# A change to a kernel

A Trainium2 kernel in raw Bass. Each change is traced through the code before it is run; then its result is given, and at the end why.

## The inputs

The reference program's inputs, by name, type and shape:

~~~text
x: float32 [2, 2048, 512]
ctx_1024: float32 [2, 77, 512]
g_xattn: float32 [1]
g_ffn: float32 [1]
L0_xattn_w_q: float32 [512, 512]
L0_xattn_w_k: float32 [512, 512]
L0_xattn_w_v: float32 [512, 512]
L0_xattn_w_o: float32 [512, 512]
L0_ffn_W_fc: float32 [2048, 512]
L0_ffn_ln_w: float32 [2048]
L0_ffn_ln_b: float32 [2048]
L0_ffn_W_proj: float32 [512, 2048]
~~~

## The kernel

This version passes the check below. Parts that the changes do not touch are left out, as marked.

~~~python
import concourse.bass as bass
from concourse import mybir
from contextlib import ExitStack
P = 128
B, T, D = 2, 2048, 512
S = 77
NH, HD = 16, 32
HF = 2048
DB = D // P
HB = HF // P
NP = T // P
HS = NH * S
# ... lines 13 to 15 left out
NCHUNK = 16
CW = 2 * HF * D // P // NCHUNK
GT = 4
NG = 2 * NP // GT
AHEAD = 3
# ... lines 21 to 37 left out
def build(nc, x, ctx_t, wq_t, wk_t, wv_t, wo_t, w_ffn, lnw, lnb, gates, out):
    f32, f16, bf16 = mybir.dt.float32, mybir.dt.float16, mybir.dt.bfloat16
# ... lines 40 to 42 left out
    ds = bass.ds
    x_v = x.rearrange("b (i p) d -> p i b d", p=P)
    out_v = out.rearrange("b (i p) d -> p i b d", p=P)
    blocks = "(k p) n -> p k n"
    keep = ExitStack()
# ... lines 48 to 55 stand in the diff
        wt = sb(keep, "wt", [P, NCHUNK, CW], f16)
        wfc = wt[:, 0:8, :].rearrange("p (k a) n -> p k (a n)", k=DB)
        wpr = wt[:, 8:16, :].rearrange("p k (a n) -> p (k a) n", a=2)
        ident = sb(keep, "ident", [P, P])
        ones = sb(keep, "ones", [P, P])
# ... lines 61 to 67 left out
        xn = sb(keep, "xn", [P, 2, D])
        st = sb(keep, "st", [P, 2, 6])
        mv = sb(keep, "mv", [P, 2, 2])
        ve = sb(keep, "ve", [P, 2])
        rs = sb(keep, "rs", [P, 2])
        less_mean = sb(keep, "less_mean", [P, 2])
        shift = sb(keep, "shift", [P, 2])
        NT = 2 * NP
        xs_tiles = xs[:].rearrange("p i s d -> p (i s) d")
        g_xn = sb(keep, "g_xn", [P, GT, D])
        g_st = sb(keep, "g_st", [P, GT, 6])
        g_mv = sb(keep, "g_mv", [P, GT, 2])
        g_ve = sb(keep, "g_ve", [P, GT])
        g_xt = sb(keep, "g_xt", [P, 2, DB, GT * P], f16)
        g_rs = sb(keep, "g_rs", [P, GT])
        aseq, ve_ready, rs_ready, xn_ready, shift_ready = (sem("a_" + n) for n in (
# ... lines 84 to 91 stand in the diff
            last.then_inc(aseq, 1)
            nc.vector.wait_ge(aseq, 2 * i + 1)
            nc.vector.memset(pad[:], 0.0)
            for s in range(2):
                last = nc.vector.bn_aggr(mv[:, s, :], st[:, s, :])
            last.then_inc(aseq, 1)
            if for_pool:
                return
            nc.vector.wait_ge(aseq, 2 * i + 2)
            nc.vector.tensor_scalar(ve[:], mv[:, :, 1], LN_EPS, X_SCALE ** -2, ALU.add, ALU.mult).then_inc(ve_ready, 1)
        def scale_x(i):
            nc.vector.wait_ge(rs_ready, i + 1)
            for s in range(2):
                nc.vector.tensor_scalar(xn[:, s, :], xs[:, ds(i, 1), s, :].rearrange("p a n -> p (a n)"),
                                        mv[:, s, 0:1], rs[:, s:s + 1], ALU.subtract, ALU.mult).then_inc(xn_ready, 1)
        def norm_group(g, tiles=range(GT), rest=True):
            for tt in tiles:
                last = nc.vector.bn_stats(g_st[:, tt, :], xs_tiles[:, ds(GT * g + tt, 1), :].rearrange("p a n -> p (a n)"))
# ... lines 110 to 124 stand in the diff
        wsc = sb(keep, "wsc", [P, HB])
        parts = sb(keep, "parts", [P, HB, 6], bf16)
        rest = sb(keep, "rest", [P, 2, HB])
        neg_half = sb(keep, "neg_half", [P, 8])
        ones_h = sb(keep, "ones_h", [P, 1], f16)
        att = ExitStack()
        with att:
            wq = sb(att, "wq", [P, 2, DB, D], f16)
# ... lines 133 to 146 stand in the diff
                "x_in", "xt_product", "xt_hi", "xt_ready", "q_product", "q_hi", "q_ready", "scores_product"))
            ax_hi, ax_lo = sem("a_x_hi"), sem("a_x_lo")
            ax_turned = [sem("a_x_turned0"), sem("a_x_turned1")]
            wraw = wt[:].rearrange("p k n -> p (k n)").bitcast(f32).rearrange("p (w k n) -> p w k n", w=4, k=DB)
            wq_r, wk_r, wv_r, wo_r = (wraw[:, n] for n in range(4))
            def transpose_x(i, s, to):
                nc.tensor.wait_ge(xn_ready, 2 * i + s + 1)
# ... lines 154 to 156 left out
            def project_q(i, half, par, to, turned=False):
                if turned:
                    for s in range(2):
                        nc.tensor.wait_ge(ax_turned[s], 16 * i - 16)
                else:
                    nc.tensor.wait_ge(xt_ready, 2 * i + 2)
# ... lines 163 to 184 left out
            def x_high(i, s, bank_):
                nc.scalar.wait_ge(xt_prod, 2 * i + s + 1)
                nc.scalar.copy(xts[i][:, 0, :, s * P:(s + 1) * P],
                               bank_[:, :].rearrange("p (k n) -> p k n", k=DB)).then_inc(xt_hi, 1)
            def x_low(i, s, bank_):
                nc.vector.wait_ge(xt_hi, 2 * i + s + 1)
                nc.vector.tensor_tensor(xts[i][:, 1, :, s * P:(s + 1) * P], bank_[:, :].rearrange("p (k n) -> p k n", k=DB),
                                        xts[i][:, 0, :, s * P:(s + 1) * P], ALU.subtract).then_inc(xt_ready, 1)
            def q_high(i, half, par, bank_):
                nc.scalar.wait_ge(q_prod, 2 * i + half + 1)
                nc.scalar.mul(qs[par][:, 0, 2 * half:2 * half + 2, :],
                              bank_[:, :].rearrange("p (t n) -> p t n", t=2), Q_SHIFT).then_inc(q_hi, 1)
            def q_low(i, half, par, bank_):
                nc.vector.wait_ge(q_hi, 2 * i + half + 1)
                nc.vector.scalar_tensor_tensor(qs[par][:, 1, 2 * half:2 * half + 2, :].rearrange("p t n -> p (t n)"),
                                               bank_[:, :], Q_SHIFT,
                                               qs[par][:, 0, 2 * half:2 * half + 2, :].rearrange("p t n -> p (t n)"),
                                               ALU.mult, ALU.subtract).then_inc(q_ready, 1)
            def scale_x_on_act(i, s):
# ... lines 204 to 211 stand in the diff
            with tmp:
                cx = sb(tmp, "cx", [P, DB, 2 * S])
                vs = sb(tmp, "vs", [P, 2, 2, NH, VW], f16)
                spread = sb(tmp, "spread", [P, 3, NJ * P], f16)
# ... lines 216 to 227 left out
                s_wq, s_wo, s_wk, s_wv, s_cx, s_small, s_x0 = (sem(n) for n in (
                    "wq_loaded", "wo_loaded", "wk_loaded", "wv_loaded", "ctx_loaded", "small_loaded", "x0_loaded"))
                (ident_made, spread_zero, spread_made, kd_zero, vs_zero, vs_ones, max_q, max_o, max_k, max_v,
                 k_prod, v_prod, rows_prod, rows_read_a, rows_read_v, qseq, oseq, kseq, vseq, pseq, sc_q, sc_k, sc_v,
                 mx_zero, wq_hi, wq_split, k_scaled, kd_hi, kd_lo, vs_hi, vs_lo, th_done, mx_row, top_found, top_spread) = (
                    sem("s_" + n) for n in (
# ... lines 234 to 246 left out
                with nc.Block() as block:
                    @block.sync
                    def _(sp):
                        sp.dma_start(cx[:], ctx_t.rearrange(blocks, p=P)).then_inc(s_cx, 16)
                        sp.dma_start(wk_r, wk_t.rearrange(blocks, p=P)).then_inc(s_wk, 16)
                        sp.dma_start(wq_r, wq_t.rearrange(blocks, p=P)).then_inc(s_wq, 16)
                        sp.dma_start(xs[:, 0], x_v[:, 0]).then_inc(s_x0, 16)
                        sp.dma_start(wv_r, wv_t.rearrange(blocks, p=P)).then_inc(s_wv, 16)
                        sp.dma_start(wo_r, wo_t.rearrange(blocks, p=P)).then_inc(s_wo, 16)
                        sp.dma_start(lnw_s[:], lnw).then_inc(s_small, 16)
                        sp.dma_start(lnb_s[:], lnb).then_inc(s_small, 16)
# ... lines 258 to 263 stand in the diff
                        g.memset(ident[:], 0.0)
                        g.memset(ones[:], 1.0)
                        g.memset(neg_half[:], -0.5)
# ... lines 267 to 274 left out
                        def rstd(i):
                            pool.wait_ge(ve_ready, i + 1)
                            g.tensor_tensor(rs[:], ve[:], neg_half[:, 0:2], ALU.pow).then_inc(rs_ready, 1)
# ... lines 278 to 293 left out
                    def _(pe):
                        mm = nc.tensor.matmul
# ... lines 296 to 349 left out
                    def _(act):
# ... lines 351 to 370 left out
                        a.activation(vs[0:S, 0, :, :, 0:HD], v_ps.rearrange("p b (h c) -> p b h c", c=HD), ACT.Copy,
                                     scale=sc[0:S, 4:5]).then_inc(vs_hi, 1)
# ... lines 373 to 381 left out
                    def _(dve):
# ... lines 383 to 450 left out
                        for n, (part, b, half) in enumerate(ROWS):
                            if n == 5:
                                dve.wait_ge(x_in, 16)
# ... lines 454 to 465 left out
            run = ExitStack()
            with run:
                pr = sb(run, "pr", [P, 2, NJ * P])
                mxs = sb(run, "mxs", [P, 2, NH])
                pt = sb(run, "pt", [P, 2, 2, NJ * P], f16)
                rc = sb(run, "rc", [P, 2, NH])
                o = sb(run, "o", [P, 2, D])
                ot = sb(run, "ot", [P, 2, 2, DB, P], f16)
# ... lines 474 to 491 stand in the diff
                 expd, pt_prod, pt_hi, pt_ready, pv_prod, rcp, normed, ot_prod, ot_hi, ot_ready, o_prod, x_done, x_added,
                 wo_hi, wo_lo, abs_done, asum_done, g_prod, tseq, thr_made, w_cmp, w_done, pr_zero) = (sem("a_" + n) for n in (
                    "maxima", "scores_shifted", "exp_done", "pt_product", "pt_hi", "pt_ready",
                    "pv_product", "rcp_done", "o_normed", "ot_product", "ot_hi", "ot_ready", "o_product", "x_done", "x_added",
                    "wo_hi", "wo_lo", "abs_done", "abs_sums_added", "gamma_product", "threshold_seq", "thresholds_made", "w_compared", "w_done", "pr_zeroed"))
                w_in, wf_in = ([sem(f"a_{n}{k}") for k in range(2)] for n in ("w_in", "wf_in"))
                with nc.Block() as block:
                    @block.sync
                    def _(sp):
                        def load_x(i):
                            sp.dma_start(xs[:, i:i + 1], x_v[:, i:i + 1]).then_inc(x_in, 16)
                        def load_sum(c):
                            if c == 1:
                                sp.wait_ge(wo_lo, 1)
                            if c >= 2:
                                sp.wait_ge(abs_done, c - 1)
                            sp.dma_start(wf[:, 2 + c % 2], w_ffn[2 * c:2 * c + 2].rearrange("c p n -> p c n")).then_inc(wf_in[c % 2], 16)
                        def load_chunk(c):
                            if c >= 2:
                                sp.wait_ge(w_done, c - 1)
# ... lines 512 to 530 stand in the diff
                                sp.wait_ge(x_in, 16 * i + 48)
                                load_x(i + 5)
                            if i:
                                for c in range(sum(CHUNKS[0:i - 1]), sum(CHUNKS[0:i])):
# ... lines 535 to 539 left out
                    def _(pool):
                        g = nc.gpsimd
                        def rstd(i):
                            pool.wait_ge(aseq, 2 * i + 2)
                            pool.wait_ge(ax_hi, 2 * i - 4)
                            g.tensor_scalar(less_mean[:], mv[:, :, 0], -1.0, None, ALU.mult)
                            g.tensor_scalar(ve[:], mv[:, :, 1], LN_EPS, X_SCALE ** -2, ALU.add, ALU.mult).then_inc(ve_ready, 1)
                            pool.wait_ge(ve_ready, i + 1)
                            g.tensor_tensor(rs[:], ve[:], neg_half[:, 0:2], ALU.pow).then_inc(rs_ready, 1)
                            pool.wait_ge(rs_ready, i + 1)
                            g.tensor_tensor(shift[:], less_mean[:], rs[:], ALU.mult).then_inc(shift_ready, 1)
                        def x_low(i):
                            for s in range(2):
                                pool.wait_ge(ax_hi, 2 * i - 4 + s + 1)
                                g.tensor_tensor(axh[:, s, 1, :], xn[:, s, :], axh[:, s, 0, :], ALU.subtract).then_inc(ax_lo, 1)
                        def add_branch(n):
                            pool.wait_ge(x_done, n + 1)
# ... lines 557 to 567 stand in the diff
                            g.tensor_scalar(wb[:], wc[c % 2][:], thr[:, 1, w:w + 1], None, ALU.is_lt).then_inc(w_cmp, 1)
                            pool.wait_ge(w_cmp, c + 1)
                            g.tensor_tensor(wt[:, c, :], wt[:, c, :], wb[:], ALU.subtract).then_inc(w_done, 1)
                        def weight_pieces():
# ... lines 572 to 577 left out
                            g.tensor_tensor(rest[:, 1, :], lnb_s[:], parts[:, :, 3], ALU.subtract).then_inc(fseq, 1)
                            pool.wait_ge(fseq, 3)
                            g.tensor_copy(parts[:, :, 1], rest[:, 0, :])
                            g.tensor_copy(parts[:, :, 4], rest[:, 1, :]).then_inc(fseq, 1)
                            pool.wait_ge(fseq, 4)
                            g.tensor_tensor(parts[:, :, 2], rest[:, 0, :], parts[:, :, 1], ALU.subtract)
                            g.tensor_tensor(parts[:, :, 5], rest[:, 1, :], parts[:, :, 4], ALU.subtract).then_inc(pieces, 1)
                        pool.wait_ge(wo_hi, 1)
# ... lines 586 to 601 stand in the diff
                            if i >= 2:
                                add_branch(2 * i - 3)
                            for c in chunks[1:]:
# ... lines 605 to 610 left out
                    def _(pe):
                        mm = nc.tensor.matmul
# ... lines 613 to 645 left out
                        def project_o(n, s, to=O, products=range(3)):
                            pe.wait_ge(ot_ready, n + 1)
                            for m in products:
                                a, b = QKV_ORDER[m]
                                for k in range(DB):
                                    last = mm(to[:, :], ot[:, s, a, k, :], wo[:, b, k, :],
# ... lines 652 to 664 stand in the diff
                        def half(i, s, par, n=None, gamma=None):
                            n = 2 * i + s
                            known = n if isinstance(n, int) else 4
                            if known:
                                pe.wait_ge(shifted, n)
                                scores(i, s, par, sc_ps)
                            if gamma is not None:
                                pe.wait_ge(q_ready, n + 2)
                                gamma_sums(gamma)
                            if known == 3:
                                pe.wait_ge(wo_lo, 1)
                            if known >= 3:
                                project_o(n - 3, 1 - s)
                            if known >= 1:
                                transpose_p(n - 1, 1 - s)
                            pe.wait_ge(q_ready, n + 2)
                            if gamma is not None:
                                pe.wait_ge(thr_made, gamma + 1)
                            project_q(i + 1, s, 1 - par, Q, turned=(known >= 2))
                            if known >= 2:
                                transpose_o(n - 2, s)
                            if known >= 1:
                                weigh_v(n - 1, 1 - s)
                        def last_half(s):
                            n = NL - 1 + s
                            pe.wait_ge(shifted, n)
# ... lines 691 to 703 stand in the diff
                                    half(2 * m + PW + 1 + k, s, (PW + 1 + k) % 2)
                        for i in range(PW + 1 + 2 * TURNS, NP - 1):
                            half(i, 0, i % 2)
                            half(i, 1, i % 2)
                        last_half(0)
                        last_half(1)
# ... lines 710 to 717 stand in the diff
                        project_o(NL - 1, 0, products=(1, 2))
                        project_o(NL, 1, to=O_LAST)
                    @block.scalar
                    def _(act):
                        a = nc.scalar
                        def exp(n, s):
                            act.wait_ge(shifted, n + 1)
                            a.activation(pr[:, s, 0:HS], pr[:, s, 0:HS], ACT.Exp, scale=esc[:]).then_inc(expd, 1)
# ... lines 726 to 732 left out
                        def o_out(n, s, known):
                            act.wait_ge(o_prod, n + 1)
# ... lines 735 to 743 stand in the diff
                        def half(i, s, par, norm_ahead=True, sums=False):
                            n = 2 * i + s
                            known = n if isinstance(n, int) else 8
                            if known >= 3:
                                o_out(n - 3, 1 - s, known - 3)
                            if known >= 1:
                                p_high(n - 1, 1 - s)
                            exp(n, s)
                            q_high(i + 1, s, 1 - par, Q)
                            if known >= 2:
                                o_high(n - 2, s)
                            if norm_ahead:
                                scale_x_on_act(i + AHEAD, s)
                            if sums:
                                abs_sum(n)
                        def last_half(s):
                            n = NL - 1 + s
# ... lines 761 to 767 stand in the diff
                            a.copy(axh[:, s, 0, :], xn[:, s, :]).then_inc(ax_hi, 1)
                        for i in range(PW + 1):
                            half(i, 0, i % 2, sums=(i < PW))
                            half(i, 1, i % 2, sums=(i < PW))
                        with act.Fori(0, TURNS) as m:
                            for k in range(2):
# ... lines 774 to 789 stand in the diff
                        def shift_scores(tile, s, banks=sc_ps):
                            n = 2 * tile
                            grids = (banks[:, 0:1024].rearrange("p (k n) -> p k n", k=2)[:, :, 0:SIDE * S].rearrange(
# ... lines 793 to 803 left out
                            v.tensor_tensor(shifted_to[1], grids[1], tops[1].unsqueeze(2).broadcast_to([P, HPB, S]),
                                            ALU.subtract).then_inc(shifted, 1)
                        def p_low(n, s):
                            for c, (j0, j1) in enumerate(PT_BLOCKS):
                                dve.wait_ge(pt_hi, 3 * n + c + 1)
                                v.scalar_tensor_tensor(pt[:, s, 1, P * j0:P * j1], P_BANKS[c][:, 0:P * (j1 - j0)], P_SCALE,
                                                       pt[:, s, 0, P * j0:P * j1], ALU.mult, ALU.subtract).then_inc(pt_ready, 1)
# ... lines 811 to 818 left out
                        def o_low(n, s, at=O):
                            dve.wait_ge(ot_hi, n + 1)
                            v.scalar_tensor_tensor(ot[:, s, 1].rearrange("p k n -> p (k n)"), at[:, :], W_SCALE,
                                                   ot[:, s, 0].rearrange("p k n -> p (k n)"),
                                                   ALU.mult, ALU.subtract).then_inc(ot_ready, 1)
                        def add_branch(n, s, at):
# ... lines 825 to 834 stand in the diff
                        def thresholds(w):
                            dve.wait_ge(g_prod, w + 1)
                            v.tensor_scalar(thr[:, 0, w:w + 1], Q[:, 0:1], 1.0 / (HF * D), GAMMA_EPS, ALU.mult, ALU.add).then_inc(tseq, 1)
                            dve.wait_ge(tseq, 2 * w + 1)
                            v.tensor_scalar(thr[:, 1, w:w + 1], thr[:, 0, w:w + 1], -0.5, None, ALU.mult).then_inc(tseq, 1)
                            dve.wait_ge(tseq, 2 * w + 2)
# ... lines 841 to 849 stand in the diff
                                dve.wait_ge(aseq, 2 * j + 1)
                                v.memset(pad[:], 0.0)
                                for k in range(2):
                                    last = v.bn_aggr(mv[:, k, :], st[:, k, :])
                                last.then_inc(aseq, 1)
                        def half(i, s, par, stats, gamma=None):
                            n = 2 * i + s
                            known = n if isinstance(n, int) else 4
                            if gamma is not None:
                                add_sums(gamma)
# ... lines 860 to 866 stand in the diff
                            if known >= 2:
# ... lines 868 to 906 stand in the diff
                        o_low(NL, 1, at=OT_LAST)
                        norm_group(1, (2, 3))
                        add_branch(NL - 1, 0, O)
                        add_branch(NL, 1, O_LAST)
        ffn = ExitStack()
        with ffn:
            GR = 8
            NZ = 2
            DQ = HB // GT
            LEAD = 6
# ... lines 917 to 929 left out
            grs = sb(ffn, "grs", [P, GT])
            gr = sb(ffn, "gr", [P, GT])
            t1 = sb(ffn, "t1", [P, GT, D])
            s12_half = t1[:, 2:4, :].bitcast(f16).rearrange("p a (k n) -> p a k n", k=2)
# ... lines 934 to 948 stand in the diff
            stored = [sem("f_stored0"), sem("f_stored1")]
            last_stored = sem("f_last_stored")
# ... lines 951 to 954 left out
            with nc.Block() as block:
                @block.sync
                def _(sp):
                    def turn(g, tt):
                        n = GT * (g - 1) + tt + 1
                        if tt == 0 and g > 1:
                            sp.wait_ge(z_prod, HB * (g - 1))
                        sp.wait_ge(xh_ready, n)
                        sp.dma_start_transpose(g_xts[g % 2][:, 0, :, tt * P:(tt + 1) * P], xh[:, 0, tt % 2, :]).then_inc(x_turned[tt % 2], 16)
                        sp.wait_ge(xl_ready, n)
                        sp.dma_start_transpose(g_xts[g % 2][:, 1, :, tt * P:(tt + 1) * P], xh[:, 1, tt % 2, :]).then_inc(x_turned[tt % 2], 16)
                    def store(g, tt):
                        sp.wait_ge(ob_ready, GT * g + tt + 1)
# ... lines 968 to 975 left out
                    for tt in range(GT):
                        sp.wait_ge(ob_ready, GT * (NG - 1) + tt + 1)
                        sp.dma_start(out_v[:, NP - 2 + tt // 2:NP - 1 + tt // 2, tt % 2, :], t1[:, tt:tt + 1, :]).then_inc(last_stored, 16)
                    for k in range(2):
                        sp.wait_ge(stored[k], 16 * (NT - GT) // 2)
                    sp.wait_ge(last_stored, 16 * GT)
                @block.gpsimd
                def _(pool):
# ... lines 984 to 986 left out
                    g_.affine_select(out=pick[:, 0, :], in_=pick[:, 0, :], compare_op=ALU.is_ge, fill=0.0, base=2,
                                     pattern=[[0, P]], channel_multiplier=-1)
# ... lines 989 to 995 stand in the diff
                            pool.wait_ge(c_done, 1)
                            pool.wait_ge(g_xn_ready, GT * g + GT)
                        tile = xs_tiles[:, ds(GT * g + tt, 1), :].rearrange("p a n -> p (a n)")
                        g_.tensor_tensor(tile, tile, cb[:], ALU.add).then_inc(x_biased, 1)
                    def group(g, norm_ahead=True):
# ... lines 1001 to 1005 left out
                        pool.wait_ge(ge_ready, g + 1)
                        g_.tensor_tensor(grs[:], ge[:], neg_half[:, 0:GT], ALU.pow).then_inc(grs_ready, 1)
# ... lines 1008 to 1012 left out
                def _(pe):
                    mm = nc.tensor.matmul
# ... lines 1015 to 1033 left out
                    def token_sums(g, first):
# ... lines 1035 to 1044 left out
                        last.then_inc(st_prod, 1)
                    def column_sums():
                        pe.wait_ge(pieces, 1)
                        for h in range(HB):
                            last = mm(XB[0:6, :], parts[:, h, :], wpr[:, h, :], start=(h == 0), stop=(h == HB - 1))
                        last.then_inc(c6, 1)
                    def spread_sums():
                        pe.wait_ge(c6_out, 1)
                        pe.wait_ge(picked, 2)
                        mm(SB[:, :], pick[:, 0, :], colsum, start=True, stop=True)
# ... lines 1055 to 1068 stand in the diff
                            if h < HB:
                                up(g, par, h, first)
                            if first and n == 0:
# ... lines 1072 to 1078 left out
                def _(act):
                    a_ = nc.scalar
                    def x_high(g, tt, first):
                        act.wait_ge(g_xn_ready, GT * g + tt + 1)
                        if not (first and tt < 2):
                            act.wait_ge(x_turned[tt % 2], 16 * GT * (g - 1) + 32 * (tt // 2))
                        a_.copy(xh[:, 0, tt % 2, :], g_xn[:, tt, :]).then_inc(xh_ready, 1)
                    def gelu(g, h, first):
                        act.wait_ge(z_prod, HB * g + h + 1)
                        if not (first and h < GR):
                            act.wait_ge(s1_done, HB * g + h - GR + 1)
# ... lines 1090 to 1117 left out
                def _(dve):
                    v = nc.vector
                    def x_low(g, tt):
                        dve.wait_ge(xh_ready, GT * (g - 1) + tt + 1)
                        v.tensor_tensor(xh[:, 1, tt % 2, :], g_xn[:, tt, :], xh[:, 0, tt % 2, :], ALU.subtract).then_inc(xl_ready, 1)
# ... lines 1123 to 1254 left out
~~~

## The check

Each version is built for the chip and then run in the instruction-level simulator with its race detector on. The run must end, and the outputs must be finite and agree with the reference within bounds. A version can fail by a data race, a semaphore race, a deadlock, NaN or inf, wrong values, a read of memory that it has not written, or a refusal by the build. The simulator fills memory that was never written with NaN and refuses most reads of bytes that still belong to an earlier tile.

## Change 1, to the kernel above

~~~diff
--- before.py
+++ after.py
@@ -48,8 +48,6 @@
     with keep:
         def sb(stack, name, shape, dt=f32):
             return stack.enter_context(nc.sbuf_tensor(name, shape, dt))
-        def bank(stack, name, n=1):
-            return stack.enter_context(nc.psum_tensor(name, [P, n * 512], f32))
         def sem(name):
             return keep.enter_context(nc.semaphore(name))
         xs = sb(keep, "xs", [P, NP, 2, D])
@@ -84,8 +82,9 @@
             "ln_seq", "ve_ready", "rs_ready", "xn_ready", "shift_ready"))
         s_x1 = sem("x1_loaded")
         pieces, fseq = sem("f_pieces_made"), sem("f_dve_seq")
-        gseq, g_ve_ready, g_rs_ready, g_xn_ready, g_xt_prod, g_xt_hi, g_xt_ready = (sem("f_" + n) for n in (
-            "ln_seq", "ve_ready", "rs_ready", "xn_ready", "xt_product", "xt_hi", "xt_ready"))
+        gseq, g_ve_ready, g_rs_ready, g_xn_ready, z_prod = (sem("f_" + n) for n in (
+            "ln_seq", "ve_ready", "rs_ready", "xn_ready", "z_product"))
+        Z_BANKS = (6, 0)
         def norm_x(i, for_pool=False):
             for s in range(2):
                 last = nc.vector.bn_stats(st[:, s, :], xs[:, ds(i, 1), s, :].rearrange("p a n -> p (a n)"))
@@ -110,15 +109,15 @@
             if not rest:
                 return
             last.then_inc(gseq, 1)
-            nc.vector.wait_ge(gseq, 2 * g + 1)
+            nc.vector.wait_ge(gseq, 2 * g - 1)
             nc.vector.memset(pad[:], 0.0)
             for tt in range(GT):
                 last = nc.vector.bn_aggr(g_mv[:, tt, :], g_st[:, tt, :])
             last.then_inc(gseq, 1)
-            nc.vector.wait_ge(gseq, 2 * g + 2)
+            nc.vector.wait_ge(gseq, 2 * g)
             nc.vector.tensor_scalar(g_ve[:], g_mv[:, :, 1], LN_EPS, X_SCALE ** -2, ALU.add, ALU.mult).then_inc(g_ve_ready, 1)
         def scale_group(g, tiles=range(GT)):
-            nc.vector.wait_ge(g_rs_ready, g + 1)
+            nc.vector.wait_ge(g_rs_ready, g)
             for tt in tiles:
                 nc.vector.tensor_scalar(g_xn[:, tt, :], xs_tiles[:, ds(GT * g + tt, 1), :].rearrange("p a n -> p (a n)"),
                                         g_mv[:, tt, 0:1], g_rs[:, tt:tt + 1], ALU.subtract, ALU.mult).then_inc(g_xn_ready, 1)
@@ -133,14 +132,15 @@
             wo = sb(att, "wo", [P, 2, DB, D], f16)
             kd = sb(att, "kd", [P, 2, 2, HS], f16)
             vd = sb(att, "vd", [P, 2, 2, NJ, 3 * VW], f16)
-            lent = g_xt[:].rearrange("p a k n -> p (a k n)").rearrange("p (b a k n) -> p b a k n", b=2, a=2, k=DB)
-            xts = (lent[:, 0], sb(att, "xt", [P, 2, DB, 2 * P], f16)[:])
-            qs = (lent[:, 1], sb(att, "q", [P, 2, DB, 2 * P], f16)[:])
+            lent_x = g_xt[:, 0].rearrange("p k n -> p (k n)").rearrange("p (a k n) -> p a k n", a=2, k=DB)
+            lent_q = g_xn[:, 0:2].rearrange("p t n -> p (t n)").bitcast(f16).rearrange("p (a k n) -> p a k n", a=2, k=DB)
+            xts = (lent_x, sb(att, "xt", [P, 2, DB, 2 * P], f16)[:])
+            qs = (lent_q, sb(att, "q", [P, 2, DB, 2 * P], f16)[:])
             axh = sb(att, "axh", [P, 2, 2, D], f16)
             esc = sb(att, "esc", [P, 1])
             sc = sb(att, "sc", [P, 8])
             osc = sb(att, "osc", [P, 1])
-            psum = att.enter_context(nc.psum_tensor("psum", [P, 8 * 512], f32))
+            psum = keep.enter_context(nc.psum_tensor("psum", [P, 8 * 512], f32))
             sc_ps = psum[:, 0:3 * 512]
             T0, T1, T2, Q, O = (psum[:, 512 * n:512 * (n + 1)] for n in range(3, 8))
             x_in, xt_prod, xt_hi, xt_ready, q_prod, q_hi, q_ready, sc_prod = (sem("a_" + n) for n in (
@@ -204,8 +204,11 @@
                 nc.scalar.wait_ge(shift_ready, i - AHEAD + 1)
                 nc.scalar.wait_ge(ax_lo, 2 * i - 5 + s)
                 nc.scalar.wait_ge(ax_turned[s], 16 * i - 32)
-                tile = xs[:, ds(i, 1), s, :].rearrange("p a n -> p (a n)")
-                nc.scalar.activation(xn[:, s, :], tile, ACT.Identity, bias=shift[:, s:s + 1], scale=rs[:, s:s + 1])
+                again = isinstance(i, int) and i >= NP
+                tile = xs[:, ds(i - NP if again else i, 1), s, :].rearrange("p a n -> p (a n)")
+                full = nc.scalar.activation(xn[:, s, :], tile, ACT.Identity, bias=shift[:, s:s + 1], scale=rs[:, s:s + 1])
+                if again:
+                    full.then_inc(g_xn_ready, 1)
                 nc.scalar.activation(axh[:, s, 0, :], tile, ACT.Identity, bias=shift[:, s:s + 1],
                                      scale=rs[:, s:s + 1]).then_inc(ax_hi, 1)
             tmp = ExitStack()
@@ -258,6 +261,9 @@
                         sp.dma_start(gate[:], gates).then_inc(s_small, 16)
                         sp.dma_start(xs[:, 1], x_v[:, 1]).then_inc(s_x1, 16)
                         sp.dma_start(xs[:, 2], x_v[:, 2]).then_inc(x_in, 16)
+                        for i in (3, 4):
+                            sp.wait_ge(x_in, 16 * i - 32)
+                            sp.dma_start(xs[:, i], x_v[:, i]).then_inc(x_in, 16)
                     @block.gpsimd
                     def _(pool):
                         g = nc.gpsimd
@@ -474,18 +480,18 @@
                 wc = [sb(run, f"wc{k}", [P, CW]) for k in range(2)]
                 wf = wt[:].rearrange("p k n -> p (k n)").bitcast(f32).rearrange("p (k a n) -> p k a n", k=4, a=2)
                 asum = sb(run, "asum", [P, 8])
+                gelu_pad = sb(run, "gelu_pad", [P, 1])
                 asum2 = sb(run, "asum2", [P, 2])
                 PW = 4
                 wb = sb(run, "wb", [P, CW], f16)
                 branch = sb(run, "branch", [P, 2, D])
-                CHUNKS = (0, 0, 1, 1, 1, 2, 1, 1, 1, 2, 1, 1, 1, 2, 1, 0)
+                CHUNKS = (0, 0, 0, 1, 2, 1, 1, 2, 1, 1, 2, 1, 1, 2, 1, 0)
                 PT_BLOCKS = ((0, 4), (4, 8), (8, NJ))
                 P_BANKS = (T0, T1, T2)
                 V_BANKS = (T0, T1)
                 V_BOTH = psum[:, 3 * 512:5 * 512].rearrange("p (a c) -> p a c", a=2)[:, :, 0:8 * VW].rearrange(
                     "p a (h c) -> p a h c", h=8)
-                GROUP = (Q, Q, sc_ps[:, 0:512], sc_ps[:, 512:1024])
-                OT_LAST, O_LAST = Q, sc_ps[:, 1024:1536]
+                OT_LAST, O_LAST = sc_ps[:, 512:1024], sc_ps[:, 1024:1536]
                 NL = 2 * NP - 1
                 TURNS = 3
                 (maxd, shifted,
@@ -512,19 +518,20 @@
                             sp.dma_start(wc[c % 2][:], w_ffn[c:c + 1].rearrange("c p n -> p (c n)")).then_inc(w_in[c % 2], 16)
                         def turn_x(i, s):
                             sp.wait_ge(ax_lo, 2 * (i - 2) + s + 1)
-                            sp.wait_ge(q_prod, 2 * i - 2)
-                            sp.dma_start_transpose(xts[i % 2][:, :, :, s * P:(s + 1) * P].rearrange("p a k n -> p (a k) n"),
+                            if i < NP:
+                                sp.wait_ge(q_prod, 2 * i - 2)
+                                to = xts[i % 2][:, :, :, s * P:(s + 1) * P]
+                            else:
+                                sp.wait_ge(q_prod, 2 * NP)
+                                to = g_xt[:, :, :, (2 * (i - NP) + s) * P:(2 * (i - NP) + s + 1) * P]
+                            sp.dma_start_transpose(to.rearrange("p a k n -> p (a k) n"),
                                                    axh[:, s].rearrange("p a n -> p (a n)")).then_inc(ax_turned[s], 16)
-                        load_x(3)
                         load_sum(0)
                         load_chunk(0)
                         load_chunk(1)
-                        sp.wait_ge(x_in, 32)
-                        load_x(4)
                         for i in range(NP):
-                            if i + 2 < NP:
-                                turn_x(i + 2, 0)
-                                turn_x(i + 2, 1)
+                            turn_x(i + 2, 0)
+                            turn_x(i + 2, 1)
                             if i < PW:
                                 load_sum(2 * i + 1)
                             if i + 5 < NP:
@@ -557,11 +564,13 @@
                             tile = xs[:, n // 2, n % 2, :]
                             g.tensor_tensor(tile, tile, branch[:, n % 2, :], ALU.add).then_inc(x_added, 1)
                         def group_rstd(n):
-                            pool.wait_ge(g_ve_ready, n + 1)
+                            pool.wait_ge(g_ve_ready, n)
                             g.tensor_tensor(g_rs[:], g_ve[:], neg_half[:, 0:GT], ALU.pow).then_inc(g_rs_ready, 1)
                         def ternarize(c):
                             w = c // 8
                             pool.wait_ge(w_in[c % 2], 16 * (c // 2) + 16)
+                            if c % 8 == 0:
+                                pool.wait_ge(thr_made, w + 1)
                             g.tensor_scalar(wt[:, c, :], wc[c % 2][:], thr[:, 0, w:w + 1], None, ALU.is_gt)
                             if c:
                                 pool.wait_ge(w_done, c)
@@ -586,16 +595,11 @@
                         g.tensor_tensor(wo[:, 1].rearrange("p k n -> p (k n)"), wo_r.rearrange("p k n -> p (k n)"),
                                         wo[:, 0].rearrange("p k n -> p (k n)"), ALU.subtract).then_inc(wo_lo, 1)
                         for i in range(NP):
-                            if i + 2 < NP:
-                                x_low(i + 2)
+                            x_low(i + 2)
                             if i >= 2:
                                 add_branch(2 * i - 4)
-                            if i + AHEAD < NP:
+                            if i + AHEAD < NP + 2:
                                 rstd(i + AHEAD)
-                            if i in (PW // 2, PW):
-                                pool.wait_ge(thr_made, 2 * i // PW)
-                            if i == NP - 2:
-                                group_rstd(0)
                             chunks = range(sum(CHUNKS[0:i]), sum(CHUNKS[0:i + 1]))
                             for c in chunks[0:1]:
                                 ternarize(c)
@@ -652,13 +656,16 @@
                                               start=(m == 0 and k == 0), stop=(m == 2 and k == DB - 1))
                             if 2 in products:
                                 last.then_inc(o_prod, 1)
-                        def transpose_group(tt):
-                            pe.wait_ge(g_xn_ready, tt + 1)
-                            if tt == 1:
-                                pe.wait_ge(g_xt_ready, 1)
+                        def first_up(h):
+                            for s in range(2):
+                                pe.wait_ge(ax_turned[s], 16 * NP)
+                            pe.wait_ge(w_done, NCHUNK // 2)
+                            to = psum[:, 512 * Z_BANKS[h]:512 * (Z_BANKS[h] + 1)]
                             for k in range(DB):
-                                last = nc.tensor.transpose(GROUP[tt][:, k * P:(k + 1) * P], g_xn[:, tt, k * P:(k + 1) * P], ident[:])
-                            last.then_inc(g_xt_prod, 1)
+                                for a in range(2):
+                                    last = mm(to, wfc[:, k, h * P:(h + 1) * P], g_xt[:, a, k, :],
+                                              start=(k == 0 and a == 0), stop=(k == DB - 1 and a == 1))
+                            last.then_inc(z_prod, 1)
                         def gamma_sums(w):
                             pe.wait_ge(asum_done, w + 1)
                             mm(Q[:, 0:1], ones[:], asum2[:, w:w + 1], start=True, stop=True).then_inc(g_prod, 1)
@@ -691,13 +698,15 @@
                             scores(NP - 1, s, 1, sc_ps)
                             project_o(n - 3, 1 - s)
                             transpose_p(n - 1, 1 - s)
-                            transpose_group(s)
                             transpose_o(n - 2, s)
+                            if s:
+                                pe.wait_ge(q_ready, 2 * NP)
+                                first_up(0)
                             weigh_v(n - 1, 1 - s)
                         pe.wait_ge(pr_zero, 1)
                         for i in range(PW + 1):
-                            half(i, 0, i % 2, gamma={PW // 2: 0, PW: 1}.get(i))
-                            half(i, 1, i % 2)
+                            half(i, 0, i % 2)
+                            half(i, 1, i % 2, gamma={PW // 2: 0, PW: 1}.get(i))
                         with pe.Fori(0, TURNS) as m:
                             for k in range(2):
                                 for s in range(2):
@@ -710,8 +719,7 @@
                         project_o(NL - 2, 1)
                         transpose_p(NL, 1)
                         transpose_o(NL - 1, 0)
-                        transpose_group(2)
-                        transpose_group(3)
+                        first_up(1)
                         weigh_v(NL, 1)
                         project_o(NL - 1, 0, products=(0,))
                         transpose_o(NL, 1, to=OT_LAST)
@@ -735,9 +743,6 @@
                             if known >= 2:
                                 act.wait_ge(x_added, n - 1)
                             a.activation(branch[:, s, :], O[:, :], ACT.Copy, scale=osc[:]).then_inc(x_done, 1)
-                        def group_high(tt):
-                            act.wait_ge(g_xt_prod, tt + 1)
-                            a.copy(g_xt[:, 0, :, tt * P:(tt + 1) * P], GROUP[tt].rearrange("p (k n) -> p k n", k=DB)).then_inc(g_xt_hi, 1)
                         def abs_sum(c):
                             act.wait_ge(wf_in[c % 2], 16 * (c // 2) + 16)
                             a.activation(wf[:, 2 + c % 2], wf[:, 2 + c % 2], ACT.Abs, accum_out=asum[:, c:c + 1]).then_inc(abs_done, 1)
@@ -761,7 +766,6 @@
                             o_out(n - 3, 1 - s, n - 3)
                             p_high(n - 1, 1 - s)
                             exp(n, s)
-                            group_high(s)
                             o_high(n - 2, s)
                         a.copy(wo[:, 0], wo_r).then_inc(wo_hi, 1)
                         for s in range(2):
@@ -774,16 +778,15 @@
                                 for s in range(2):
                                     half(2 * m + PW + 1 + k, s, (PW + 1 + k) % 2)
                         for i in range(PW + 1 + 2 * TURNS, NP - 1):
-                            half(i, 0, i % 2, norm_ahead=(i + AHEAD < NP))
-                            half(i, 1, i % 2, norm_ahead=(i + AHEAD < NP))
+                            half(i, 0, i % 2, norm_ahead=(i + AHEAD < NP + 2))
+                            half(i, 1, i % 2, norm_ahead=(i + AHEAD < NP + 2))
                         last_half(0)
                         last_half(1)
                         o_out(NL - 2, 1, NL)
                         p_high(NL, 1)
                         o_high(NL - 1, 0)
-                        group_high(2)
-                        group_high(3)
                         o_high(NL, 1, at=OT_LAST)
+                        a.activation(gelu_pad[:], osc[:], ACT.Gelu)
                     @block.vector
                     def _(dve):
                         v = nc.vector
@@ -825,10 +828,6 @@
                             dve.wait_ge(o_prod, n + 1)
                             tile = xs[:, n // 2, s, :]
                             v.scalar_tensor_tensor(tile, at[:, :], osc[:], tile, ALU.mult, ALU.add).then_inc(x_done, 1)
-                        def group_low(tt):
-                            dve.wait_ge(g_xt_hi, tt + 1)
-                            v.tensor_tensor(g_xt[:, 1, :, tt * P:(tt + 1) * P], GROUP[tt].rearrange("p (k n) -> p k n", k=DB),
-                                            g_xt[:, 0, :, tt * P:(tt + 1) * P], ALU.subtract).then_inc(g_xt_ready, 1)
                         def add_sums(w):
                             dve.wait_ge(abs_done, PW * (w + 1))
                             v.tensor_reduce(asum2[:, w:w + 1], asum[:, PW * w:PW * (w + 1)], AX.X, ALU.add).then_inc(asum_done, 1)
@@ -841,9 +840,12 @@
                             v.tensor_scalar(thr[:, 0, w:w + 1], thr[:, 1, w:w + 1], -1.0, None, ALU.mult).then_inc(thr_made, 1)
                         def stats_ahead(i, s):
                             j = i + AHEAD
-                            if s == 0:
+                            again = isinstance(i, int) and j >= NP
+                            if again:
+                                dve.wait_ge(x_added, 2 * (j - NP) + s + 1)
+                            elif s == 0:
                                 dve.wait_ge(x_in, 16 * i + 32)
-                            last = v.bn_stats(st[:, s, :], xs[:, ds(j, 1), s, :].rearrange("p a n -> p (a n)"))
+                            last = v.bn_stats(st[:, s, :], xs[:, ds(j - NP if again else j, 1), s, :].rearrange("p a n -> p (a n)"))
                             if s:
                                 last.then_inc(aseq, 1)
                                 dve.wait_ge(shift_ready, i)
@@ -860,7 +862,12 @@
                             shift_scores(n, s)
                             if gamma is not None:
                                 thresholds(gamma)
-                            stats(i + 1, s)
+                            if not known:
+                                dve.wait_ge(x_in, 32)
+                                norm_x(AHEAD, for_pool=True)
+                                dve.wait_ge(aseq, 2 * AHEAD + 2)
+                            if stats:
+                                stats(i + 1, s)
                             if known >= 1:
                                 p_low(n - 1, 1 - s)
                             q_low(i + 1, s, 1 - par, Q)
@@ -868,39 +875,27 @@
                                 o_low(n - 2, s)
                             if known >= 1:
                                 norm_o(n - 1, 1 - s)
-                        def group_stats(i, s):
-                            if s == 0:
-                                dve.wait_ge(x_added, GT)
-                            norm_group(0, (2 * s, 2 * s + 1), rest=(s == 1))
-                        def group_scale(i, s):
-                            scale_group(0, (2 * s, 2 * s + 1))
-                        STATS = {NP - 4: lambda i, s: None, NP - 3: group_stats, NP - 2: group_scale}
                         def last_half(s):
                             n = NL - 1 + s
                             shift_scores(n, s)
                             p_low(n - 1, 1 - s)
-                            group_low(s)
                             o_low(n - 2, s)
                             norm_o(n - 1, 1 - s)
                         v.memset(pr[:, :, HS:NJ * P], 0.0).then_inc(pr_zero, 1)
-                        dve.wait_ge(x_in, 32)
-                        norm_x(AHEAD, for_pool=True)
                         for i in range(PW + 1):
-                            half(i, 0, i % 2, stats_ahead, gamma={PW // 2: 0, PW: 1}.get(i))
-                            half(i, 1, i % 2, stats_ahead)
+                            half(i, 0, i % 2, stats_ahead)
+                            half(i, 1, i % 2, stats_ahead, gamma={PW // 2: 0, PW: 1}.get(i))
                         with dve.Fori(0, TURNS) as m:
                             for k in range(2):
                                 for s in range(2):
                                     half(2 * m + PW + 1 + k, s, (PW + 1 + k) % 2, stats_ahead)
                         for i in range(PW + 1 + 2 * TURNS, NP - 1):
-                            half(i, 0, i % 2, STATS.get(i, stats_ahead))
-                            half(i, 1, i % 2, STATS.get(i, stats_ahead))
+                            half(i, 0, i % 2, stats_ahead if i < NP - 2 else None)
+                            half(i, 1, i % 2, stats_ahead if i < NP - 2 else None)
                         last_half(0)
                         last_half(1)
                         p_low(NL, 1)
                         o_low(NL - 1, 0)
-                        group_low(2)
-                        group_low(3)
                         norm_o(NL, 1)
                         dve.wait_ge(x_added, 2 * GT)
                         norm_group(1, (0, 1), rest=False)
@@ -934,15 +929,12 @@
             colsum = t1[0:6, 0, :]
             pick = t1[0:6, 1, 0:2 * P].rearrange("p (a n) -> p a n", a=2)
             ob = sb(ffn, "ob", [P, 2, D])
-            Z = [bank(ffn, f"Z{k}") for k in range(NZ)]
-            R = [bank(ffn, f"R{k}") for k in range(GT)]
-            XB = bank(ffn, "XB")
-            SB = bank(ffn, "SB")
+            Z, R, (XB, SB) = ([psum[:, 512 * n:512 * (n + 1)] for n in ns] for ns in (Z_BANKS, (1, 2, 3, 4), (5, 7)))
             (picked, c6, c6_out, cwb, c_done,
-             z_prod, gelu_done, sq_done, s1_done, s2_done, gw_hi, gw_ready, r_prod, st_prod, sseq, ge_ready, grs_ready,
+             gelu_done, sq_done, s1_done, s2_done, gw_hi, gw_ready, r_prod, st_prod, sseq, ge_ready, grs_ready,
              r_read, fin, ob_ready, sums_hi, sums_lo, sums_out, x_biased, xh_ready, xl_ready) = (sem("f_" + n) for n in (
                 "pick_made", "column_sums", "column_sums_out", "column_sums_bcast", "consts_done",
-                "z_product", "gelu_done",
+                "gelu_done",
                 "sq_done", "s1_done", "s2_done", "gw_hi", "gw_ready", "r_product", "stats_product", "stats_seq", "ge_ready",
                 "grs_ready", "r_read", "final_seq", "ob_ready", "sums_hi", "sums_lo", "sums_out", "x_biased", "x_hi", "x_lo"))
             x_turned = [sem("f_x_turned0"), sem("f_x_turned1")]
@@ -989,7 +981,7 @@
                     g_.affine_select(out=pick[:, 1, :], in_=pick[:, 1, :], compare_op=ALU.is_ge, fill=0.0, base=-3,
                                      pattern=[[0, P]], channel_multiplier=1).then_inc(picked, 1)
                     def rstd(g):
-                        pool.wait_ge(g_ve_ready, g + 1)
+                        pool.wait_ge(g_ve_ready, g)
                         g_.tensor_tensor(g_rs[:], g_ve[:], neg_half[:, 0:GT], ALU.pow).then_inc(g_rs_ready, 1)
                     def bias(g, tt):
                         if tt == 0:
@@ -1055,14 +1047,12 @@
                         mm(XB[:, :], pick[:, 1, :], colsum, start=True, stop=True).then_inc(cwb, 1)
                     def group(g, par, first=False):
                         if first:
-                            pe.wait_ge(g_xt_ready, GT)
+                            column_sums()
                         else:
                             pe.wait_ge(x_turned[0], 16 * GT * g)
                             pe.wait_ge(x_turned[1], 16 * GT * g)
-                        for h in range(LEAD):
+                        for h in range(NZ if first else 0, LEAD):
                             up(g, par, h, first)
-                            if first and h == 2:
-                                column_sums()
                         for n in range(HB):
                             down(g, n // GT, n % GT, first)
                             h = n + LEAD
~~~

### Trace

1. Hunks in order.
- `bank` is dropped.
- `g_xt_prod/hi/ready` are dropped, `z_prod` moves up and `Z_BANKS=(6,0)` is added.
- `norm_group` and `scale_group` waits are lowered for a first call at g=1.
- `xts[0]` stays in `g_xt[:,0]` and `qs[0]` moves to `g_xn[:,0:2]`; `psum` is kept.
- `scale_x_on_act` serves i=16,17 and increments `g_xn_ready`.
- x tiles 3 and 4 load in the first block.
- `gelu_pad` is added, `CHUNKS` is new, and `OT_LAST` is bank 1.
- `turn_x` runs to 17 and writes `g_xt`.
- Pool: `x_low` and `rstd` run to 17, and the `thr_made` wait sits in `ternarize`.
- PE: `first_up` replaces `transpose_group`, and gamma moves to s=1.
- ACT and DVE: the group copies are gone, stats run to tile 17, and `norm_x(3)` moves into half(0,0).
- FFN: Z, R, XB and SB are slices of `psum`; `column_sums` comes first, and `up` starts at 2.

2. Shapes of the lent buffers. `g_xt[:,0]` holds 4*512 = 2048 f16, and the view needs 2*4*256 = 2048. `g_xn[:,0:2]` holds 1024 f32 = 4096 B, and the q view needs 2048 f16 = 4096 B. The transpose target `g_xt[:,:,:,128 cols]` merges (a k): the a stride of 2048 equals 4*512. Each column start is a multiple of 256 B from the base, and the dtype is 2-byte into SBUF, as the Trainium skill asks of a DMA transpose.

3. Does `turn_x(16)` overwrite live data? It writes `g_xt[:,0]`, which is `xts[0]`, last read by `project_q(14)`. `sp.wait_ge(q_prod, 2 * NP)` asks for 32, the last `project_q(15,1)`, later in PE order. `g_xt[:,1]` no longer holds q. Nothing live is hit. In the other direction, `qs[0]` in `g_xn` is last read by `scores(14,1)`. The printed run block does not call `scale_group`, so group 1's rows are not written there.

4. Can that wait for 32 deadlock? ACT half(14,0) ends with `scale_x_on_act(17,0)`, which waits `ax_turned[0]` for 16*17-32 = 240, the completion of `turn_x(16,0)`. That needs `project_q(15,1)` on PE in half(14,1). Before it PE needs, among others:
- shifted 29;
- ot_ready 27, from `o_low(26)` in half(14,0);
- the exp of n=28;
- q_ready 31, from `q_low(15,0)`.
All of ACT's share (`p_high(27)`, `exp(28)`, `q_high(15,0)`, `o_high(26)`) precedes `scale_x_on_act` in half(14,0). DVE half(14,0) has `stats` None and waits for nothing of Pool's there. The transpose and O bank waits inside left-out lines are not seen. On the printed lines q_prod reaches 32, the turn completes, and ACT goes on.

5. Does Pool block this ring? Pool i=14 runs `x_low(16)` (ax_hi 29 and 30, from half(13)), `add_branch(24)`, then `rstd(17)`. The last needs aseq 36 and ax_hi 30. aseq is 8 after tile 3 and 36 after tile 17, and DVE reaches tile 17 in half(13) because `i < NP - 2`. Then comes `ternarize(15)`. Prefix sums of `CHUNKS` are 0,0,0,1,3,4,5,7,8,9,11,12,13,15,16,16. Chunk 15 appears to be loaded at SP i=14 behind `turn_x(16)`; the exact load call is left out. Up to `project_q(15,1)`, PE half(14,1) does not need Pool past `add_branch(24)`; the later `o_out(26)` waits x_added 25, reached with n=24. So SP gets free, chunk 15 arrives, then `add_branch(25)`, then `x_low(17)`.

6. Transpose counts. Turns 2 to 17 give 16 turns per s, so 256, matching `16 * NP` in `first_up`. The wait for 240 is not mixed with turn 17: that is issued after ax_lo 31 or 32, which follows the ACT write that waited for 240. ax_hi totals 2 + 2*15 = 32, and ax_lo totals 32. `xn` reuse at i=16 waits ax_lo 27+s, exactly `x_low(15,s)`. At i=17 it waits 29+s, `x_low(16,s)`.

7. Are tiles 0 and 1 final when normalised again? `stats_ahead` with j=16 waits x_added 1 and 2; with j=17, 3 and 4. Pool adds n=0 to 3 at i=2 and 3. ACT's read follows through aseq, `rstd` and `shift_ready`. In the Fori half i is at most 10, so j is at most 14. `mv` is protected by `shift_ready >= i`: at param 14 that is 14, `rstd(16)`. The scale and epsilon are the same as in `norm_group`, so values agree; hi and lo are rebuilt from `xn - hi`.

8. Is `norm_x(3)` in its new place safe? `if not known` holds only at n=0. The following `aseq >= 8` protects `st` before `stats_ahead(1,0)` writes it. x_in: tile 2 gives 16, tile 3 gives 32, tile 4 gives 48, each issued after the previous count. SP's next load at i=0 waits 48, and stats for tile 4 wait 16*1+32 = 48. `x_in` never counts two loads in flight.

9. Thresholds. Gamma 0 runs in half(2,1), with `abs_done` 4 from ACT n=3. PE first waits q_ready 7, which frees Q, then `gamma_sums`, then thr_made before `project_q`. Chunk 0 is ternarized at Pool i=3 after thr_made 1, chunk 8 at i=9 after thr_made 2. Pool has already run `rstd(6)` when it stops on thr_made, so DVE is not starved. Sums use chunks 8 to 15 of `wt`, and all eight sums precede thr_made 2.

10. PSUM banks. `first_up(0)` writes bank 6 (Q) after q_ready 32, past ACT's and DVE's last reads. `first_up(1)` writes bank 0 after `transpose_p(NL)`; exp(31) waits shifted 32, the DVE read of the scores. That expd stands between inside `transpose_p` is left out. `OT_LAST` in bank 1 follows the same point, and `O_LAST` stays in bank 2. No later printed writer touches 6 or 0. FFN maps R to 1-4, XB 5 and SB 7, so the eight banks are disjoint. Each `first_up` opens with `start` and touches one bank of 512 columns, a legal single-bank output. It reads `wfc` columns from chunks 0-7, covered by w_done 8.

11. FFN counts. z_prod is 2 on entry and `up` continues at h=2, landing in Z[0] = bank 6; its wait on gelu is left out. g_xn_ready is 4 from ACT, as `GT*g+tt+1` expects. gseq after group 1 is 2, matching `2 * g`; `g_ve_ready` is 1, matching g. `rstd` and `group_rstd` both use g. `column_sums` now goes first into bank 5, with `pieces` waited.

12. `gelu_pad`: ACT Gelu from `osc`, a [P,1] SBUF operand already in use, into a new tile nobody reads. It has no increment, and its bytes may be reused in FFN; the end of the Block must order that. The Trainium skill does not say how Block ends. Space grows by one small column.

13. Weighing. The riskiest new access is `turn_x(16)` into `g_xt` while attention still runs; `sp.wait_ge(q_prod, 2 * NP)` closes it, and step 4 shows the wait can be met. The remaining doubt is in left-out lines and in the uncounted `gelu_pad` write. The forecast is that the version passes.

Verdict before the run: it passes the check (chance of passing: 80 in 100).

### Result

The version passed the check. It also gave the right result on a Trainium2 chip.

## Why change 1 passed

A near version read memory that it had not written, or went out of bounds:

~~~text
RuntimeError: Attempt to read data for psum tensor banks (id: 2) accessed memory that's potentially conflicting with
  - psum (line 145, 
~~~

From that version to this one:

~~~diff
--- before.py
+++ after.py
@@ -49,6 +49,4 @@
         def sb(stack, name, shape, dt=f32):
             return stack.enter_context(nc.sbuf_tensor(name, shape, dt))
-        def bank(stack, name, n=1):
-            return stack.enter_context(nc.psum_tensor(name, [P, n * 512], f32))
         def sem(name):
             return keep.enter_context(nc.semaphore(name))
@@ -143,5 +141,5 @@
             sc = sb(att, "sc", [P, 8])
             osc = sb(att, "osc", [P, 1])
-            psum = att.enter_context(nc.psum_tensor("psum", [P, 8 * 512], f32))
+            psum = keep.enter_context(nc.psum_tensor("psum", [P, 8 * 512], f32))
             sc_ps = psum[:, 0:3 * 512]
             T0, T1, T2, Q, O = (psum[:, 512 * n:512 * (n + 1)] for n in range(3, 8))
@@ -932,6 +930,5 @@
             pick = t1[0:6, 1, 0:2 * P].rearrange("p (a n) -> p a n", a=2)
             ob = sb(ffn, "ob", [P, 2, D])
-            banks = bank(ffn, "banks", 8)
-            Z, R, (XB, SB) = ([banks[:, 512 * n:512 * (n + 1)] for n in ns] for ns in (Z_BANKS, (1, 2, 3, 4), (5, 7)))
+            Z, R, (XB, SB) = ([psum[:, 512 * n:512 * (n + 1)] for n in ns] for ns in (Z_BANKS, (1, 2, 3, 4), (5, 7)))
             (picked, c6, c6_out, cwb, c_done,
              gelu_done, sq_done, s1_done, s2_done, gw_hi, gw_ready, r_prod, st_prod, sseq, ge_ready, grs_ready,
~~~

The change most easily breaks where PSUM results cross from attention into the feed-forward block. `first_up(0)` and `first_up(1)` now write the first two products through `psum`, in banks 6 and 0 (`Z_BANKS = (6, 0)`). The FFN loop starts at `range(NZ if first else 0, LEAD)`, so it never recomputes them. It must read what attention left.

`psum = keep.enter_context(...)` keeps that one tensor alive across the boundary, and `Z` is sliced from it, so producer and consumer share both the bytes and the owner.

The near version opened `psum` in `att` and took a fresh `banks = bank(ffn, "banks", 8)`. Its message says a read of `banks` met memory potentially conflicting with `psum`. All eight banks were taken each time, and bank numbers matched, but the contents belonged to the ended tensor. The reader is not named; likely it is the first Gelu read of a Z bank, whose body is left out.

The rule comes from the message and the check's statement: most reads of bytes that still belong to an earlier tile are refused. Whether the near version would give right values on a chip was not run. The passing version did.

`first_up(0)` also needs bank 6 free: `pe.wait_ge(q_ready, 2 * NP)` waits for 32, the last `q_low`.

The trace in hindsight. The forecast was right, but the deciding risk was barely met. Step 1 notes "`psum` is kept", and steps 10 and 11 follow banks 6 and 0 into FFN with z_prod at 2; none asks who owns those bytes once `att` closes, which is what the near version got wrong. Step 13 ranks `turn_x(16)` as riskiest; its closure by `q_prod` 32 and `ax_turned` 240 recounts correctly. Steps 4, 5, 10 and 11 rested partly on left-out lines: bank waits, the chunk load, the wait inside `transpose_p`, and the gelu wait. Step 12 left the end of the Block open. The pass and the chip run support these on this program; they do not prove the general behaviour of Block.

To carry over. When a change lets one phase produce a PSUM result that a later phase reads, check that both use the same live tensor, and not merely the same bank number under a new allocation.
